# A change to a kernel

A Trainium2 kernel in raw Bass. Each change is traced through the code before it is run; then its result is given, and at the end why.

## The inputs

The reference program's inputs, by name, type and shape:

~~~text
L0_attn_hidden: float32 [4, 1024, 256]
L0_attn_Wq: float32 [256, 256]
L0_attn_Wk: float32 [256, 256]
L0_attn_Wv: float32 [256, 256]
L0_attn_Wo: float32 [256, 256]
L0_ffn_gate_w: float32 [8, 256]
L0_ffn_lb_bias: float32 [8]
L0_ffn_expert_gate_w: float32 [8, 128, 256]
L0_ffn_expert_up_w: float32 [8, 128, 256]
L0_ffn_expert_down_w: float32 [8, 256, 128]
L0_ffn_shared_gate_w: float32 [256, 256]
L0_ffn_shared_up_w: float32 [256, 256]
L0_ffn_shared_down_w: float32 [256, 256]
~~~

## The kernel

This version passes the check below. Parts that the changes do not touch are left out, as marked.

~~~python
from contextlib import ExitStack
import concourse.bass as bass
from concourse import mybir
F32 = mybir.dt.float32
F32R = mybir.dt.float32r
I32 = mybir.dt.int32
BF16 = mybir.dt.bfloat16
ALU = mybir.AluOpType
ACT = mybir.ActivationFunctionType
AX = mybir.AxisListType
P = 128
D = 256
# ... lines 13 to 20 left out
E = 8
# ... lines 22 to 35 left out
def layer(nc, x, wqkvo, wgate, bias, wffn, identity, consts, out):
    T = x.shape[0]
    NT = T // P
    NG = T // GT
    GPB = 1024 // GT
    XC = 8
    NS = wffn.shape[1] - E
# ... lines 43 to 45 left out
    EW = 4
    at, NCONST = constants(T)
    with ExitStack() as ctx:
        def sb(name, shape, dt=F32):
            return ctx.enter_context(nc.sbuf_tensor(name, shape, dt))
        def sem(name):
            return ctx.enter_context(nc.semaphore(name))
# ... lines 53 to 84 left out
        onesf = sb("onesf", [P, P])
# ... lines 86 to 88 left out
        wfraw = sb("wfraw", [P, NS + EW, 6 * P])
        cst = sb("cst", [P, NCONST])
        before = sb("before", [P, P], BF16)
# ... lines 92 to 104 left out
        counts = sb("counts", [P, 4, E])
        tile_e, tile_w = sb("tile_e", [P, NTS]), sb("tile_w", [P, NTS])
        tile_ei, tile_row = sb("tile_ei", [P, NTS + 2], I32), sb("tile_row", [P, NTS], I32)
        zin = sb("zin", [P, 4, ZR])
        h1 = sb("h1", [P, 2, 2, P])
        dest_f, dest = sb("dest_f", [P, 4]), sb("dest", [P, 4], I32)
        bdflat = bd[:, :, :, :].rearrange("p a b c -> p (a b c)")
        wF = [bdflat[:, h * 8192:h * 8192 + (E + NS) * 6 * P].rearrange("p (e c) -> p e c", e=E + NS) for h in range(2)]
        wAflat = wA[:, :, :, :, :].rearrange("p a w k c -> p (a w k c)")
        raw_of = [wfraw[:, NS + e, :] for e in range(EW)] + [
            f(wAflat[:, c:c + 6 * P]) for c in (0, 6 * P, 2048, 2048 + 6 * P)]
        z1 = wAflat[:, 0:2 * 2 * D].rearrange("p (b a c) -> p b a c", b=2, a=2)
        hT = wAflat[:, 2048:2048 + 2 * 2 * P].rearrange("p (b a c) -> p b a c", b=2, a=2)
        ps = ctx.enter_context(nc.psum_tensor("ps", [P, 8, 512], F32))
        S = [ps[:, 2 * i:2 * i + 2, :] for i in range(2)]
        yo = wfraw[:, :, :].rearrange("p e c -> p (e c)")[:, 0:4 * D].rearrange("p (b c) -> p b c", b=4)
        hf = o[:, 0, :, :].rearrange("p b c -> p (b c)").rearrange("p (e c) -> p e c", e=2)
        sg = y
        hh = [bdflat[:, 8192 * e + 7680:8192 * (e + 1)].rearrange("p (a c) -> p a c", a=2) for e in range(NS)]
        ya = [v[:, :, :, :, :].rearrange("p a t h c -> p (a t h c)")[:, 0:K * TPG * D].rearrange(
            "p (j t d) -> p j t d", j=K, t=TPG) for v in (vt, vm)]
        ya += [wfraw[:, :, :].rearrange("p e c -> p (e c)")[:, c:c + K * TPG * D].rearrange(
            "p (j t d) -> p j t d", j=K, t=TPG) for c in (4 * D, 4 * D + K * TPG * D)]
        table = [probs[:, i, 0:NTS * E].rearrange("p (t e) -> p t e", e=E) for i in range(2)]
        esc = probs[:, 0, 640:640 + NT * E].rearrange("p (t e) -> p t e", e=E)
        token_sum = probs[:, 0, 896:896 + NT]
        wsum = probs[:, 1, 640:640 + E]
        few = probs[:, 1, 704:704 + E * NT].rearrange("p (e k) -> p e k", e=E)
        def const(name):
            return cst[:, at[name][0]:at[name][0] + at[name][1]]
        kTflat = kT[:, :, :, :, :, :].rearrange("p a b k c q -> p (a b k c q)")
        s_zt = [sem(f"zT_loaded_{i}") for i in range(5)]
        zt_places = [qy[:, 0], qy[:, 1]] + [flat[:, c:c + 2 * KT * GT].rearrange("p (a k c) -> p a k c", a=2, k=KT)
                                            for flat, c in ((kTflat, 0), (kTflat, 1024), (wAflat, 3072))]
        zt_order = [g % 2 for g in range(GA)] + [(g - GA) % 5 for g in range(GA, NG)]
        zt_of = [(zt_places[n], s_zt[n], 16 * (zt_order[:g].count(n) + 1)) for g, n in enumerate(zt_order)]
        PV, RT, BANK_A, BANK_B = 4, 5, 6, 7
        pv = ps[:, PV, 0:HPT * 2 * VC].rearrange("p (a b) -> p a b", a=HPT)
        s_x = [sem(f"x_loaded_{i}") for i in range(XC)]
        s_w2 = sem("weights_vo_loaded")
        s_w = sem("weights_loaded")
        s_id, s_const = sem("identity_loaded"), sem("constants_loaded")
        s_wcp = sem("weights_copied")
        s_wf = sem("ffn_weights_loaded")
        s_pool = sem("pool_setup")
        s_setup = sem("constants_ready")
        s_v1 = sem("ones_beside_v")
        s_wA = sem("attention_weights_split")
        s_wAl = sem("attention_weights_lo")
        s_bd0 = sem("bd_zeroed")
        s_bn = [sem(f"bn_stats_{i}_ready") for i in range(2)]
        s_st = [sem(f"mean_var_{i}_ready") for i in range(2)]
        s_ve = [sem(f"var_eps_{i}_ready") for i in range(2)]
        s_rs = [sem(f"rstd_{i}_ready") for i in range(2)]
        s_yz = [sem("y_ready"), sem("z_ready")]
        s_yTp, s_yTh, s_yTl = sem("yT_in_psum"), sem("yT_hi"), sem("yT_lo")
        s_qp, s_qh, s_ql = sem("q_in_psum"), sem("q_hi"), sem("q_lo")
        s_kp, s_kh, s_kl = sem("k_in_psum"), sem("k_hi"), sem("k_lo")
        s_vp, s_v = sem("v_in_psum"), sem("v_copied")
        s_halo = sem("key_halo_copied")
        s_bd = [sem("bd_loaded_0"), sem("bd_loaded_1")]
        s_S, s_R, s_RT = sem("scores_in_psum"), sem("block_maxima"), sem("maxima_transposed")
        s_nm, s_nh, s_nl = sem("neg_max"), sem("neg_max_hi"), sem("neg_max_lo")
        s_mr = [sem("mrow_loaded_0"), sem("mrow_loaded_1")]
        s_M, s_P = sem("scores_shifted"), sem("probs_ready")
        s_pv, s_rd, s_o = sem("pv_in_psum"), sem("denominators"), sem("o_ready")
        s_oTp, s_oTh, s_oTl = sem("oT_in_psum"), sem("oT_hi"), sem("oT_lo")
        s_wo, s_x2 = sem("attention_out_in_psum"), sem("x2_ready")
        s_zTp, s_zTh, s_zTl = sem("zT_in_psum"), sem("zT_hi"), sem("zT_lo")
        s_lgp, s_lg = sem("logits_in_psum"), sem("logits_ready")
        s_zst = sem("zT_stored")
        s_tok = sem("tokens_numbered")
        s_rk, s_cum, s_sl, s_ix, s_sc = (sem("ranking_step"), sem("places_in_psum"), sem("slot_step"),
                                         sem("slots_ready"), sem("rows_scattered"))
        s_cnt, s_fo, s_fill, s_tab, s_tw = (sem("counts_in_psum"), sem("fill_places"), sem("tiles_filled"),
                                            sem("tile_table"), sem("tile_weights"))
        s_zin, s_ysc = [sem(f"rows_loaded_{i}") for i in range(4)], [sem(f"rows_out_{i}") for i in range(4)]
        s_T, s_zh, s_zl = sem("rows_transposed"), sem("rows_hi"), sem("rows_lo")
        s_g1, s_s1, s_h1 = sem("tile_gate_up"), sem("tile_silu"), sem("tile_hidden")
        s_hT, s_hTh, s_hTl = sem("hidden_transposed"), sem("hiddenT_hi"), sem("hiddenT_lo")
        s_d1, s_y1, s_ds, s_df = sem("tile_out"), sem("tile_scaled"), sem("tile_places"), sem("tile_places_float")
        s_ya = [sem(f"expert_rows_{i}") for i in range(4)]
        s_yy, s_cb = sem("expert_rows_together"), sem("expert_rows_added")
        s_wG = sem("router_weights_split")
        s_esc = sem("router_scores")
        s_rt, s_cs, s_tot = sem("routing_step"), sem("column_sums"), sem("totals_in_psum")
# ... lines 191 to 195 left out
        w_copy = nc.dram_tensor("w_copy", (P, E - EW, 6 * P), F32, kind="Internal").ap()
# ... lines 197 to 199 left out
        def wait_apart(eng, s, value):
            if not isinstance(value, int):
                value = eng.to_reg(value)
                eng.wait_ge(s_w, 16)
            eng.wait_ge(s, value)
        def after(eng, s, value):
            if not isinstance(value, int) or value > 0:
                eng.wait_ge(s, value)
        def sweep(eng, step, prologue, epilogue):
            prologue()
            for g in range(4):
                step(g, g // 2, g % 2, min(g, 3), 2)
            with eng.Fori(2, NG // 2 - 1) as i:
                step(2 * i, i, 0, 3, 2)
                step(2 * i + 1, i, 1, 3, 2)
            step(NG - 2, NG // 2 - 1, 0, 3, 1)
            step(NG - 1, NG // 2 - 1, 1, 3, 0)
            epilogue()
        def sweep_tiles(eng, tile, begin=None):
            def eight(q, first, last):
                if begin:
                    begin(q)
                for m in range(8):
                    tile(q, m, first, last)
            eight(0, True, False)
            with eng.Fori(1, NTS // 8 - 1) as q:
                eight(q, False, False)
            eight(NTS // 8 - 1, False, True)
        def later(q, m, d):
            return 8 * q + m + d, 2 * q + (m + d) // 4, (m + d) % 4
        XPC = NT // XC
        with nc.Block() as block:
            @block.sync
            def _(eng):
                xv = x.rearrange("(t p) d -> p t d", p=P)
                eng.dma_start(xs[:, 0:XPC, :], xv[:, 0:XPC, :]).then_inc(s_x[0], 16)
                eng.dma_start(identf[:, :], identity).then_inc(s_id, 16)
                eng.dma_start(wraw[:, 0:1024], wqkvo[:, 0:1024]).then_inc(s_w, 16)
                eng.dma_start(wraw[:, 1024:2048], wqkvo[:, 1024:2048]).then_inc(s_w2, 16)
                eng.dma_start(graw[:, :, :], wgate).then_inc(s_const, 16)
                eng.dma_start(biasb[:, :], bias.partition_broadcast(P)).then_inc(s_const, 16)
                eng.dma_start(cst[:, :], consts).then_inc(s_const, 16)
# ... lines 242 to 256 stand in the diff
                        eng.dma_start(
                            f(bd[HD * h:HD * h + HD, par, :, WIN * h:WIN * h + WIN]),
                            f(qT[HD * h:HD * h + HD, :, :, :]).rearrange("p a k (b c) -> p (a k b) c", c=WIN)
                        ).then_inc(s_bd[par], 16)
                def load_mrow(b, pb):
                    eng.wait_ge(s_nl, b + 1)
                    eng.dma_start(f(mrow[:, pb, :]).rearrange("h (a c) -> h a c", c=32),
                                  f(negs[:, pb, :])).then_inc(s_mr[pb], 16)
                def store_zt(G):
                    eng.wait_ge(s_zTl, G + 1)
                    eng.wait_ge(s_zTh, G + 1)
                    dst = zT_dram[G] if isinstance(G, int) else zT_dram[bass.ds(G, 1), :, :].rearrange("o p c -> p (o c)")
                    eng.dma_start(dst, f(zT[:, :, :, :]).rearrange("p a k c -> p (a k c)")).then_inc(s_zst, 16)
                def step(g, half, par, old, ahead):
# ... lines 271 to 277 stand in the diff
                            eng.wait_ge(s_wcp, 16 * (E - EW))
                            eng.dma_start(raw_of[EW + n], w_copy[:, n, :]).then_inc(s_wf, 16)
                        if n == 0 and ahead:
                            if old == 0:
                                eng.wait_ge(s_bd0, 3)
                            eng.wait_ge(s_ql, g + 2)
                            eng.wait_ge(s_qh, g + 2)
                            load_bd(g + 1, 1 - par, range(0, 5))
                        if n == 1 and ahead:
                            load_bd(g + 1, 1 - par, range(5, 8))
                        if n == 2 and old >= 2:
                            store_zt(g - 2)
                def prologue():
                    eng.wait_ge(s_bd0, 2)
                    eng.wait_ge(s_ql, 1)
                    eng.wait_ge(s_qh, 1)
                    load_bd(0, 0, range(8))
                    load_mrow(0, 0)
                def epilogue():
                    eng.wait_ge(s_S, BPG * NG)
                    eng.wait_ge(s_zst, 32)
                    for g in range(2):
                        eng.dma_start(f(qy[:, g, :, :, :]).rearrange("p a k c -> p (a k c)"), zT_dram[g]).then_inc(s_zt[g], 16)
                    store_zt(NG - 2)
                    store_zt(NG - 1)
                    eng.wait_ge(s_zst, 16 * NG)
                sweep(eng, step, prologue, epilogue)
                eng.wait_ge(s_setup, 1)
                eng.wait_ge(s_fo, 1)
                for e in range(E):
                    row = eng.value_load(fill_at[0:1, e:e + 1], min_val=0, max_val=E * REGION - P)
                    eng.dma_start(z_slots[bass.ds(row, P), :], fill[:, :]).then_inc(s_fill, 16)
                eng.dma_start(z_slots[E * REGION:E * REGION + P, :], fill[:, :]).then_inc(s_fill, 16)
                eng.wait_ge(s_fill, 16 * (E + 1))
                eng.wait_ge(s_sc, 64 * NG)
                eng.wait_ge(s_tab, 1)
                row_regs = [eng.alloc_register(f"row_{m}") for m in range(8)]
                def rows_of(q):
                    eng.load(row_regs, tile_row[0:1, bass.ds(8 * q, 8)])
                def load_rows(q8, m8, first, last):
                    t, q, m = later(q8, m8, 0)
                    row = eng.snap(row_regs[m8], min_val=0, max_val=E * REGION)
                    read = (t - 3, 2 * (t - 3)) if isinstance(t, int) else (eng.to_reg(t - 3), eng.to_reg(2 * (t - 3)))
                    after(eng, s_T, read[0])
                    after(eng, s_df, read[1])
                    eng.dma_start(zin[:, m, :], z_slots[bass.ds(row, P), :]).then_inc(s_zin[m], 16)
# ... lines 324 to 345 left out
            def _(eng):
# ... lines 347 to 365 left out
                chain(eng.memset(onesf[:, :], 1.0))
# ... lines 367 to 378 left out
                chain(eng.tensor_copy(before[:, :], const("before")))
# ... lines 380 to 403 left out
                def expert_lo(e):
                    eng.wait_ge(s_wFh, e + 1)
                    eng.tensor_tensor(wF[1][:, e, :], raw_of[e], f(wF[0][:, e, :]), ALU.subtract).then_inc(s_wFl, 1)
# ... lines 407 to 435 left out
            def _(eng):
# ... lines 437 to 441 left out
                def bank(n):
                    return ps[:, n, :].rearrange("p (a c) -> p a c", a=2)
# ... lines 444 to 485 left out
                def maxima_T(b, n):
# ... lines 487 to 489 left out
                    eng.transpose(ps[0:32, RT, 0:P], rmax[:, (n or 0) % 2, :], identf[:, :]).then_inc(s_RT, 1)
# ... lines 491 to 506 left out
                def oT_of(G, par):
                    eng.wait_ge(s_o, 2 * BPG * (G + 1))
                    for n in range(BPG):
                        mm = eng.transpose(ps[:, BANK_B, n * P:(n + 1) * P], o[:, par, n, :], identf[:, :])
                    mm.then_inc(s_oTp, 1)
                def wo_of(G):
                    eng.wait_ge(s_oTl, G + 1)
                    for t in range(TPG):
                        for c in range(2):
                            mm = product(bank(BANK_B)[:, t, :], lambda a: oT[:, a, c, 2 * t:2 * t + 2, :].rearrange("p b q -> p (b q)"),
                                         lambda b: wA[:, b, 3, c, :], c == 0, c == 1)
                    mm.then_inc(s_wo, 1)
                def zT_of(G, par):
                    eng.wait_ge(s_x2, TPG * (G + 1))
                    eng.wait_ge(s_yz[1], TPG * (G + 1))
                    transposes(z[:, par], BANK_B, s_zTp)
                def logits_of(G):
                    eng.wait_ge(s_zTl, G + 1)
                    for t in range(TPG):
                        for k in range(KT):
                            for a in range(2):
                                mm = eng.matmul(ps[:, BANK_B, 16 * t:16 * t + 16], zT[:, a, k, t * P:(t + 1) * P],
# ... lines 529 to 531 left out
                def places_of(G):
                    eng.wait_ge(s_rk, 10 * G + 8)
                    one = [sel[:, bass.ds(TPG * G + t, 1), :].rearrange("p o e -> p (o e)") for t in range(TPG)]
                    out = [ps[:, RT, 256 + E * t:256 + E * (t + 1)] for t in range(TPG)]
# ... lines 536 to 591 left out
                def prologue():
# ... lines 593 to 596 left out
                    k_of(0, BANK_B)
# ... lines 598 to 615 left out
                                         lambda b: zt_of[g][0][:, b, k, :], k == 0, k == KT - 1)
                    mm.then_inc(s_gu, 1)
                def down(i):
                    e = i % NS
                    eng.wait_ge(s_hl, i + 1)
                    after(eng, s_acc, i - 1)
                    for t in range(TPG):
                        mm = product(bank(2 + e)[:, t, :], lambda a: hh[e][:, a, t * P:(t + 1) * P],
                                     lambda b: wF[b][:, E + e, 4 * P:6 * P], True, True)
                    mm.then_inc(s_yd, 1)
                def epilogue():
                    eng.wait_ge(s_nm, BPG * NG)
                    places_of(NG - 3)
                    pv_of(BPG * NG - 1, 1, BPG - 1, True)
                    eng.wait_ge(s_wSl, 1)
                    gate_up(0)
                    eng.wait_ge(s_zTl, NG - 1)
                    oT_of(NG - 1, 1)
                    gate_up(1)
                    wo_of(NG - 1)
                    down(0)
                    eng.wait_ge(s_x2, TPG * NG)
                    logits_of(NG - 2)
                    gate_up(2)
                    eng.wait_ge(s_lg, NG - 1)
                    zT_of(NG - 1, 1)
                    eng.wait_ge(s_ix, NG - 2)
                    places_of(NG - 2)
                    down(1)
                    gate_up(3)
                    logits_of(NG - 1)
                    down(2)
                    gate_up(4)
                    eng.wait_ge(s_ix, NG - 1)
                    places_of(NG - 1)
                    down(3)
                    gate_up(5)
                    eng.wait_ge(s_ix, NG)
                    eng.matmul(ps[:, RT, 288:288 + E], onesb[:, :], seen[:, :], start=True, stop=True).then_inc(s_cnt, 1)
                sweep(eng, step, prologue, epilogue)
# ... lines 656 to 664 stand in the diff
                def weights(e, a, c0, c1):
                    return wF[a][:, bass.ds(e, 1), c0:c1].rearrange("p o c -> p (o c)")
                def rows_T(t, q, m):
                    eng.wait_ge(s_zin[m], 16 * (q + 1))
                    after(eng, s_zl, t - 1)
                    for k in range(KT):
                        mm = eng.transpose(ps[:, 4 + m % 2, k * P:(k + 1) * P], zin[:, m, k * P:(k + 1) * P], identf[:, :])
                    mm.then_inc(s_T, 1)
                def tile_gate_up(t, q, m, reg):
                    e = eng.snap(expert_regs[reg], min_val=0, max_val=E - 1)
                    eng.wait_ge(s_zl, t + 1)
                    after(eng, s_h1, t - 1)
                    for k in range(KT):
                        mm = product(ps[:, m % 2, 0:2 * P], lambda a: z1[:, m % 2, a, k * P:(k + 1) * P],
                                     lambda b: weights(e, b, 2 * k * P, 2 * (k + 1) * P), k == 0, k == KT - 1)
# ... lines 680 to 685 stand in the diff
                    e = eng.snap(expert_regs[reg], min_val=0, max_val=E - 1)
                    eng.wait_ge(s_hTl, t + 1)
                    if isinstance(t, int) and t < 2:
                        eng.wait_ge(s_acc, NS * GA - 1 + t)
                    after(eng, s_y1, t - 1)
                    product(ps[:, 2 + m % 2, 0:D], lambda a: hT[:, m % 2, a, :],
                            lambda b: weights(e, b, 4 * P, 6 * P), True, True).then_inc(s_d1, 1)
                def tile(q, m, first, last):
                    if not (last and m >= 6):
                        rows_T(*later(q, m, 2))
                    if not (last and m == 7):
                        tile_gate_up(*later(q, m, 1), m + 2)
# ... lines 698 to 704 stand in the diff
                eng.wait_ge(s_wFl, E)
                experts_of(0)
                tile_gate_up(0, 0, 0, 1)
                down(NS * GA - 1)
                eng.wait_ge(s_hf, NS * GA)
                sweep_tiles(eng, tile, experts_of)
                eng.wait_ge(s_h1, NTS)
                gate_up(NS * GA)
                tile_down(NTS - 1, NTS // 4 - 1, 3, 8)
                eng.wait_ge(s_y1, NTS)
                for i in range(NS * GA, NS * NG):
                    if i + 1 < NS * NG:
                        gate_up(i + 1)
                    down(i)
            @block.scalar
            def _(eng):
                def flat(ap):
                    return ap.rearrange("p a k c -> p (a k c)")
                def hi_of(dst, src_bank, s_in, s_out, G):
                    eng.wait_ge(s_in, G + 1)
                    eng.copy(dst, ps[:, src_bank, :].rearrange("p (a c) -> p a c", a=2)).then_inc(s_out, 1)
                def v_copy(G, par):
                    if isinstance(G, int) and G == 0:
                        eng.wait_ge(s_v1, 3)
                    eng.wait_ge(s_vp, G + 1)
                    src = ps[:, BANK_A, :].rearrange("p (t h d) -> p t h d", t=TPG, h=H)
                    eng.copy(vt[:, par, :, :, 0:HD].rearrange("p t h d -> p (t h) d"),
                             src.rearrange("p t h d -> p (t h) d"))
                    eng.copy(vm[64:P, par, :, :, 0:HD].rearrange("p t h d -> p (t h) d"),
                             src[0:64].rearrange("p t h d -> p (t h) d"))
                    eng.copy(vm[0:64, par, 1, :, 0:HD], src[64:P, 0])
                    eng.copy(vm[0:64, 1 - par, 0, :, 0:HD], src[64:P, 1]).then_inc(s_v, 1)
                def k_hi(G, par, at=BANK_A):
                    hi_of(kT[:, par, 0, :, 1:BPG + 1, :].rearrange("p k b c -> p k (b c)"), at, s_kp, s_kh, G)
                def exp_of(b, n, first):
                    eng.wait_ge(s_M, b + 1)
                    if not (first and n < 2):
                        eng.wait_ge(s_pv, b - 1)
                    eng.activation(probs[:, n % 2, :], S[n % 2].rearrange("p a c -> p (a c)"), ACT.Exp,
                                   scale=HD ** -0.5).then_inc(s_P, 1)
                def oT_hi(G):
                    eng.wait_ge(s_oTp, G + 1)
                    eng.copy(oT[:, 0, :, :, :].rearrange("p c b q -> p b c q"),
                             ps[:, BANK_B, :].rearrange("p (b c q) -> p b c q", b=BPG, c=2)).then_inc(s_oTh, 1)
                def zT_hi(G, stored):
                    if stored:
                        eng.wait_ge(s_zst, 16 * G)
                    hi_of(zT[:, 0, :, :], BANK_B, s_zTp, s_zTh, G)
                def step(g, half, par, old, ahead):
                    for n in range(BPG):
                        if old == 0 and n == 0:
                            eng.wait_ge(s_wAl, 2)
                        if n == BPG - 1 and ahead == 0:
                            eng.wait_ge(s_wf, 16 * (1 + EW))
                            eng.wait_ge(s_S, BPG * NG)
                            eng.copy(wF[0][:, E:E + NS, :], wfraw[:, 0:NS, :]).then_inc(s_wSh, 1)
                        exp_of(BPG * g + n, n, old == 0)
                        if n == 0 and ahead:
                            hi_of(qT[:, 0, :, :], BANK_A, s_qp, s_qh, g + 1)
                        if n == 0 and old:
                            oT_hi(g - 1)
                        if n == 1 and ahead:
                            eng.wait_ge(s_kl, g + 1)
                            eng.copy(kT[:, 1 - par, :, :, 0, :].rearrange("p a k c -> p (a k) c"),
                                     f(kT[:, par, :, :, BPG, :]).rearrange("p a k c -> p (a k) c")).then_inc(s_halo, 1)
                            k_hi(g + 1, 1 - par)
                        if n == 2 and ahead:
                            v_copy(g + 1, 1 - par)
                        if n == 3 and ahead == 2:
                            hi_of(yT[:, 0, :, :], BANK_A, s_yTp, s_yTh, g + 2)
                        if n == 3 and old:
                            zT_hi(g - 1, old >= 2)
                def prologue():
                    for h in range(2):
                        eng.wait_ge((s_w, s_w2)[h], 16)
                        eng.copy(wA[:, 0, 2 * h:2 * h + 2, :, :].rearrange("p w k c -> p (w k c)"),
                                 wraw[:, h * 1024:(h + 1) * 1024]).then_inc(s_wA, 1)
                        if h == 0:
                            hi_of(yT[:, 0, :, :], BANK_A, s_yTp, s_yTh, 0)
                    hi_of(qT[:, 0, :, :], BANK_A, s_qp, s_qh, 0)
                    k_hi(0, 0, BANK_B)
                    v_copy(0, 0)
                    hi_of(yT[:, 0, :, :], BANK_A, s_yTp, s_yTh, 1)
                def silu_of(i):
                    eng.wait_ge(s_gu, i + 1)
                    after(eng, s_hf, i - 1)
                    eng.activation(sg[:, i % NS, :], ps[:, i % NS, 0:GT], ACT.Silu).then_inc(s_sg, 1)
                def hidden_hi_of(i):
                    eng.wait_ge(s_hf, i + 1)
                    after(eng, s_yd, i - 1)
                    eng.copy(hh[i % NS][:, 0, :], hf[:, i % NS, :]).then_inc(s_hh, 1)
                    g = i // NS
                    if i % NS == NS - 1:
                        later_groups = [n for n in range(g + 1, NG) if zt_order[n] == zt_order[g]][:1]
                        for n in later_groups:
                            eng.dma_start(f(zt_of[n][0]), zT_dram[n].rearrange("p (a k c) -> p a k c", a=2, k=KT)
                                          ).then_inc(zt_of[n][1], 16)
                def expert_hi(e):
                    if e == EW:
                        eng.wait_ge(s_wf, 16 * (1 + E))
                    eng.copy(wF[0][:, e, :], raw_of[e]).then_inc(s_wFh, 1)
                def epilogue():
                    silu_of(0)
                    expert_hi(0)
                    oT_hi(NG - 1)
                    hidden_hi_of(0)
                    expert_hi(1)
                    silu_of(1)
                    hidden_hi_of(1)
                    expert_hi(2)
                    silu_of(2)
                    expert_hi(3)
                    zT_hi(NG - 1, True)
                    hidden_hi_of(2)
                    expert_hi(4)
                sweep(eng, step, prologue, epilogue)
                def rows_hi(t, q, m):
                    eng.wait_ge(s_T, t + 1)
                    after(eng, s_g1, t - 1)
                    eng.copy(z1[:, m % 2, 0, :], ps[:, 4 + m % 2, 0:D]).then_inc(s_zh, 1)
                for i in range(3, NS * GA):
                    silu_of(i)
                    if i == NS * GA - 1:
                        eng.wait_ge(s_wFl, E)
                        rows_hi(0, 0, 0)
                        rows_hi(1, 0, 1)
                    hidden_hi_of(i)
                    if i < E - 2:
                        expert_hi(i + 2)
                    if i == 4:
                        eng.wait_ge(s_rk, 10 * NG)
                        eng.activation(esc, logits[:, :, :], ACT.Sigmoid).then_inc(s_esc, 1)
                for n in range(2, 5):
                    g = GA + n
                    eng.dma_start(f(zt_of[g][0]), zT_dram[g].rearrange("p (a k c) -> p a k c", a=2, k=KT)
                                  ).then_inc(zt_of[g][1], 16)
                def silu(t, q, m):
                    eng.wait_ge(s_g1, t + 1)
                    after(eng, s_h1, t - 1)
                    eng.activation(h1[:, m % 2, 0, :], ps[:, m % 2, 0:P], ACT.Silu).then_inc(s_s1, 1)
                def hidden_hi(t, q, m):
                    eng.wait_ge(s_hT, t + 1)
                    after(eng, s_d1, t - 1)
                    eng.copy(hT[:, m % 2, 0, :], ps[:, 6 + m % 2, 0:P]).then_inc(s_hTh, 1)
                def scaled(t, q, m):
                    eng.wait_ge(s_d1, t + 1)
                    after(eng, s_ysc[m], 16 * q)
                    w = tile_w[:, t:t + 1] if isinstance(t, int) else tile_w[:, bass.ds(t, 1)]
                    eng.activation(yo[:, m, :], ps[:, 2 + m % 2, 0:D], ACT.Copy, scale=w).then_inc(s_y1, 1)
# ... lines 854 to 862 left out
                eng.wait_ge(s_tw, 1)
# ... lines 864 to 869 left out
            def _(eng):
                def lo_of(dst, hi, src_bank, s_in, s_out, G):
                    eng.wait_ge(s_in, G + 1)
                    eng.tensor_tensor(dst, ps[:, src_bank, :].rearrange("p (a c) -> p a c", a=2), f(hi),
# ... lines 874 to 877 left out
                def oT_lo(G):
                    eng.wait_ge(s_oTh, G + 1)
                    eng.tensor_tensor(oT[:, 1, :, :, :].rearrange("p c b q -> p b c q"),
                                      ps[:, BANK_B, :].rearrange("p (b c q) -> p b c q", b=BPG, c=2),
# ... lines 882 to 890 left out
                def normalise(which, G, par=0, sent=False):
# ... lines 892 to 894 left out
                    for t in range(TPG):
                        eng.tensor_scalar((y, z[:, par])[which][:, t, 0:D],
                                          xs[:, bass.ds(TPG * G + t, 1), :].rearrange("p o d -> p (o d)"),
                                          mv[:, which, t, 0:1], rstd[:, which, t:t + 1], ALU.subtract, ALU.mult
# ... lines 899 to 905 left out
                def neg_max(b, n):
                    eng.wait_ge(s_RT, b + 1)
                    eng.tensor_reduce(negm[:, n % 2, :], ps[0:32, RT, 0:P].rearrange("p (g q) -> p q g", g=4), AX.X,
# ... lines 909 to 914 left out
                def o_of(b, par, n):
# ... lines 916 to 919 left out
                    for c in range(2):
                        sl = slice(64 * c, 64 * c + 64)
                        eng.wait_ge(s_rd, 2 * b + c + 1)
                        eng.tensor_tensor(o[sl, par, n, :].rearrange("p (a d) -> p a d", d=HD),
                                          pv[sl, :, VC * c:VC * c + HD],
                                          rden[sl, :].unsqueeze(2).to_broadcast([64, HPT, HD]),
                                          ALU.mult).then_inc(s_o, 1)
                def residual(G):
                    eng.wait_ge(s_wo, G + 1)
                    for t in range(TPG):
                        xt = xs[:, bass.ds(TPG * G + t, 1), :].rearrange("p o d -> p (o d)")
                        eng.tensor_tensor(xt, xt, ps[:, BANK_B, t * D:(t + 1) * D], ALU.add).then_inc(s_x2, 1)
                    wait_apart(eng, s_x2, TPG * (G + 1))
                def logits_add(G):
                    eng.wait_ge(s_lgp, G + 1)
                    eng.tensor_reduce(logits[:, bass.ds(TPG * G, TPG), :],
                                      ps[:, BANK_B, 0:32].rearrange("p (t a e) -> p t e a", t=2, a=2), AX.X,
                                      ALU.add).then_inc(s_lg, 1)
                def link(ins, value):
                    ins.then_inc(s_rk, 1)
                    eng.wait_ge(s_rk, value)
                def comparisons(G):
# ... lines 942 to 946 left out
                    link(eng.tensor_tensor(lg, lg, biasb[:, :].unsqueeze(1).to_broadcast([P, TPG, E]), ALU.add), 10 * G + 1)
                    eng.tensor_tensor(cmp_gt[:, :, :, :], other, own, ALU.is_gt).then_inc(s_rk, 1)
                    link(eng.tensor_tensor(cmp_eq[:, :, :, :], other, own, ALU.is_equal), 10 * G + 3)
                    link(eng.tensor_tensor(cmp_eq[:, :, :, :], cmp_eq[:, :, :, :], lower, ALU.mult), 10 * G + 4)
                def ranks(G):
                    link(eng.tensor_tensor(cmp_gt[:, :, :, :], cmp_gt[:, :, :, :], cmp_eq[:, :, :, :], ALU.add), 10 * G + 5)
                    link(eng.tensor_reduce(rank[:, :, :], cmp_gt[:, :, :, :], AX.X, ALU.add), 10 * G + 6)
# ... lines 954 to 958 left out
                def first_expert(G, par):
                    eng.wait_ge(s_rk, 10 * G + 8)
                    link(eng.tensor_tensor(cmp_gt[:, :, 0, :], chosen[:, 0, :, :],
                                           const("expert").unsqueeze(1).to_broadcast([P, TPG, E]), ALU.mult), 10 * G + 9)
                    link(eng.tensor_reduce(z[:, par, :, D + 1], cmp_gt[:, :, 0, :], AX.X, ALU.add), 10 * G + 10)
# ... lines 964 to 967 left out
                def places(G, par):
                    eng.wait_ge(s_cum, G + 1)
                    eng.tensor_tensor(slots[:, :, :], ps[:, RT, 256:256 + TPG * E].rearrange("p (t e) -> p t e", e=E),
# ... lines 971 to 974 left out
                    eng.tensor_tensor(slot_of[:, :, :, :], slots[:, :, :].unsqueeze(1).to_broadcast([P, K, TPG, E]),
                                      chosen[:, :, :, :], ALU.mult).then_inc(s_sl, 1)
# ... lines 977 to 982 left out
                def step(g, half, par, old, ahead):
                    for n in range(BPG):
# ... lines 985 to 1010 left out
                        if n == 0:
                            if ahead:
                                lo_of(qT[:, 1, :, :], qT[:, 0, :, :], BANK_A, s_qh, s_ql, g + 1)
                            if ahead == 2:
                                for c in (1,) if old == 0 else range(2, XC) if old == 2 else ():
# ... lines 1016 to 1029 left out
                        if n == 3:
                            if ahead == 2:
                                lo_of(yT[:, 1, :, :], yT[:, 0, :, :], BANK_A, s_yTh, s_yTl, g + 2)
                            if old:
                                lo_of(zT[:, 1, :, :], zT[:, 0, :, :], BANK_B, s_zTh, s_zTl, g - 1)
                def prologue():
# ... lines 1036 to 1053 left out
                    k_lo(0, 0, BANK_B)
# ... lines 1055 to 1063 left out
                def hidden_of(i):
# ... lines 1065 to 1067 left out
                    eng.tensor_tensor(hf[:, e, :], sg[:, e, :], ps[:, e, GT:2 * GT], ALU.mult).then_inc(s_hf, 1)
                def accumulate(i):
# ... lines 1070 to 1073 left out
                    eng.tensor_tensor(xg, xg, ps[:, 2 + e, :], ALU.add).then_inc(s_acc, 1)
# ... lines 1075 to 1078 left out
                def epilogue():
# ... lines 1080 to 1086 left out
                    statistics(1, NG - 1)
                    accumulate(0)
                    logits_add(NG - 2)
                    hidden_lo_of(1)
                    hidden_of(2)
                    normalise(1, NG - 1, 1, True)
                    routing(NG - 2, 0)
                    lo_of(zT[:, 1, :, :], zT[:, 0, :, :], BANK_B, s_zTh, s_zTl, NG - 1)
                    places(NG - 2, 0)
                    accumulate(1)
                    hidden_lo_of(2)
                    hidden_of(3)
                    logits_add(NG - 1)
                    routing(NG - 1, 1)
                    accumulate(2)
                    hidden_lo_of(3)
                    hidden_of(4)
                    places(NG - 1, 1)
                sweep(eng, step, prologue, epilogue)
                count = [0]
                def link(ins):
                    count[0] += 1
                    ins.then_inc(s_rt, 1)
                    eng.wait_ge(s_rt, count[0])
                tokens, tiles, tiles_end, mean_w = (counts[:, i, :] for i in range(4))
                def over_tiles(ap):
                    return ap.unsqueeze(1).to_broadcast([P, NTS, E])
                def count_tiles():
                    eng.wait_ge(s_cnt, 1)
                    eng.wait_ge(s_pv, BPG * NG)
                    link(eng.tensor_copy(tokens, ps[:, RT, 288:288 + E]))
                    eng.tensor_tensor(fill_at[:, :], tokens, const("region"), ALU.add).then_inc(s_fo, 1)
                    link(eng.tensor_tensor(few, tokens.unsqueeze(2).to_broadcast([P, E, NT]),
                                           const("tile_rows").unsqueeze(1).to_broadcast([P, E, NT]), ALU.is_gt))
                    link(eng.tensor_reduce(tiles, few, AX.X, ALU.add))
                    link(eng.tensor_tensor(few[:, :, 0:E], tiles.unsqueeze(1).to_broadcast([P, E, E]),
                                           const("upto").rearrange("p (e f) -> p e f", e=E), ALU.mult))
                    link(eng.tensor_reduce(tiles_end, few[:, :, 0:E], AX.X, ALU.add))
                def tile_table():
                    link(eng.tensor_tensor(table[0], const("tile").unsqueeze(2).to_broadcast([P, NTS, E]),
                                           over_tiles(tiles_end), ALU.is_ge))
# ... lines 1128 to 1133 stand in the diff
                    link(eng.tensor_tensor(tile_w[:, :], tile_w[:, :], table[0][:, :, 0], ALU.add))
                    link(eng.memset(tile_ei[:, :], 0))
                    link(eng.tensor_scalar(tile_ei[:, 1:NTS + 1], tile_e[:, :], 1.0 * (E - 1), None, ALU.min))
                    link(eng.tensor_scalar(tile_row[:, :], tile_w[:, :], 1.0 * E * REGION, None, ALU.min))
                    eng.memset(h1[:, 0, 0, 0:1], 0.0).then_inc(s_tab, 1)
                def token_weights():
                    eng.wait_ge(s_esc, 1)
                    link(eng.tensor_tensor(esc, esc, sel[:, :, :], ALU.mult))
                    link(eng.tensor_reduce(token_sum, esc, AX.X, ALU.add))
                def weight_sums():
                    link(eng.tensor_scalar(token_sum, token_sum, 1e-8, None, ALU.add))
                    link(eng.reciprocal(token_sum, token_sum))
                    link(eng.tensor_tensor(esc, esc, token_sum.unsqueeze(2).to_broadcast([P, NT, E]), ALU.mult))
                    eng.tensor_reduce(wsum, esc.rearrange("p t e -> p e t"), AX.X, ALU.add).then_inc(s_cs, 1)
                def mean_weights():
# ... lines 1149 to 1161 stand in the diff
                                      ALU.subtract).then_inc(s_zl, 1)
                def destinations(t, q, m):
                    eng.wait_ge(s_zin[m], 16 * (q + 1))
                    ef = tile_e[:, t:t + 1] if isinstance(t, int) else tile_e[:, bass.ds(t, 1)]
                    eng.tensor_scalar(dest_f[:, m:m + 1], zin[:, m, D + 1:D + 2], ef, 1.0 * T,
                                      ALU.not_equal, ALU.mult).then_inc(s_df, 1)
                    eng.wait_ge(s_df, 2 * t + 1)
                    eng.tensor_tensor(dest_f[:, m:m + 1], dest_f[:, m:m + 1], zin[:, m, D:D + 1], ALU.add).then_inc(s_df, 1)
                for i in range(4, NS * GA):
                    if i > 4:
                        hidden_of(i)
                    if i == NS * GA - 1:
                        for t in range(2):
                            rows_lo(t, 0, t)
                            destinations(t, 0, t)
                        hidden_lo_of(i)
                    accumulate(i - 1)
                    if i < NS * GA - 1:
                        hidden_lo_of(i)
                    if i in between:
                        between[i]()
                def hidden(t, q, m):
                    eng.wait_ge(s_s1, t + 1)
                    after(eng, s_hT, t - 1)
                    eng.tensor_tensor(h1[:, m % 2, 1, :], h1[:, m % 2, 0, :], ps[:, m % 2, P:2 * P], ALU.mult).then_inc(s_h1, 1)
                def hidden_lo(t, q, m):
                    eng.wait_ge(s_hTh, t + 1)
                    eng.tensor_tensor(hT[:, m % 2, 1, :], ps[:, 6 + m % 2, 0:P], f(hT[:, m % 2, 0, :]),
                                      ALU.subtract).then_inc(s_hTl, 1)
                def destinations_int(t, q, m):
                    eng.wait_ge(s_df, 2 * t + 2)
                    after(eng, s_ysc[m], 16 * q)
                    eng.tensor_copy(dest[:, m:m + 1], dest_f[:, m:m + 1]).then_inc(s_ds, 1)
                def tile(q, m, first, last):
                    if not (last and m >= 6):
                        rows_lo(*later(q, m, 2))
                        destinations(*later(q, m, 2))
                    if not (last and m == 7):
                        hidden(*later(q, m, 1))
                    hidden_lo(*later(q, m, 0))
# ... lines 1202 to 1221 left out
def kernel(**inputs):
# ... lines 1223 to 1256 left out
    arrays = {
# ... lines 1258 to 1261 left out
        "wffn": np.stack(ffn, 1),
# ... lines 1263 to 1272 left out
~~~

## The check

Each version is built for the chip and then run in the instruction-level simulator with its race detector on. The run must end, and the outputs must be finite and agree with the reference within bounds. A version can fail by a data race, a semaphore race, a deadlock, NaN or inf, wrong values, a read of memory that it has not written, or a refusal by the build. The simulator fills memory that was never written with NaN and refuses most reads of bytes that still belong to an earlier tile. The race detector takes semaphore waits and drains, with what follows from them, as order. Queue order serves between TensorE's matmuls and transposes, except in the row-tile case below; on another engine it does not order a compute instruction's write after an earlier compute instruction's read, whatever the distance. It also counts as data races, when nothing orders them, two engines on one PSUM bank and 32-partition quadrant, reads included; two matmuls from different row tiles of one tiling mode into one bank and quadrant; and two Pool instructions in which different Q7 cores both read or both write the same 16 partitions, the cores being counted from each operand's start partition. A wait on an engine's compute instruction covers its earlier compute instructions. Most reads of SBUF or PSUM bytes last written under another tensor's name are refused, padding included.

## Change 1, to the kernel above

~~~diff
--- before.py
+++ after.py
@@ -242,15 +242,17 @@
                 def load_x(i):
                     eng.dma_start(xs[:, i * XPC:(i + 1) * XPC, :],
                                   xv[:, i * XPC:(i + 1) * XPC, :]).then_inc(s_x[i], 16)
-                load_x(1)
+                for i in range(1, 5):
+                    load_x(i)
                 def load_in_step(g, n):
-                    if g < 2 and 4 * g + n + 2 < XC:
-                        load_x(4 * g + n + 2)
-                    if g == 1 and n == 2:
+                    if g < 2 and n >= 2 and 3 + 2 * g + n < XC:
+                        load_x(3 + 2 * g + n)
+                    if (g, n) == (1, 3):
                         eng.dma_start(wfraw[:, 0:NS, :], wffn[:, E:E + NS, :]).then_inc(s_wf, 16)
-                    if g == 2:
-                        eng.dma_start(w_copy[:, n, :], wffn[:, EW + n, :]).then_inc(s_wcp, 16)
-                    if g == 3:
+                    if g in (2, 3) and n >= 2:
+                        c = 2 * (g - 2) + n - 2
+                        eng.dma_start(w_copy[:, c, :], wffn[:, EW + c, :]).then_inc(s_wcp, 16)
+                    if g == NG - 2:
                         eng.dma_start(wfraw[:, NS + n, :], wffn[:, n, :]).then_inc(s_wf, 16)
                 def load_bd(g, par, heads):
                     for h in heads:
@@ -271,7 +273,7 @@
                     for n in range(BPG):
                         if ahead or n < BPG - 1:
                             load_mrow(BPG * g + n + 1, (n + 1) % 2)
-                        if isinstance(g, int) and g < 4:
+                        if isinstance(g, int):
                             load_in_step(g, n)
                         if ahead == 0:
                             eng.wait_ge(s_vp, NG)
@@ -656,9 +658,9 @@
                 for i in range(4, NS * GA - 2):
                     down(i)
                     gate_up(i + 2)
-                    if i == 8:
+                    if i == 9:
                         eng.wait_ge(s_cs, 1)
-                        eng.matmul(ps[:, PV, 0:E], onesf[:, :], wsum, start=True, stop=True).then_inc(s_tot, 1)
+                        eng.matmul(ps[:, BANK_B, 0:E], onesf[:, :], wsum, start=True, stop=True).then_inc(s_tot, 1)
                 expert_regs = [eng.alloc_register(f"expert_{m}") for m in range(10)]
                 def experts_of(q):
                     eng.load(expert_regs, tile_ei[0:1, bass.ds(8 * q, 10)])
@@ -680,6 +682,8 @@
                     mm.then_inc(s_g1, 1)
                 def hidden_T(t, q, m):
                     eng.wait_ge(s_h1, t + 1)
+                    if isinstance(t, int) and t == 1:
+                        eng.wait_ge(s_tw, 1)
                     after(eng, s_hTl, t - 1)
                     eng.transpose(ps[:, 6 + m % 2, 0:P], h1[:, m % 2, 1, :], identf[:, :]).then_inc(s_hT, 1)
                 def tile_down(t, q, m, reg):
@@ -698,7 +702,6 @@
                     hidden_T(*later(q, m, 0))
                     if not (first and m == 0):
                         tile_down(*later(q, m, -1), m)
-                eng.wait_ge(s_tw, 1)
                 rows_T(0, 0, 0)
                 rows_T(1, 0, 1)
                 down(NS * GA - 2)
@@ -1128,6 +1131,7 @@
                     link(eng.tensor_reduce(tile_e[:, :], table[0], AX.X, ALU.add))
                     link(eng.tensor_tensor(table[0], table[0], over_tiles(tiles), ALU.mult))
                     link(eng.tensor_reduce(tile_w[:, :], table[0], AX.X, ALU.add))
+                def tile_places():
                     link(eng.tensor_tensor(tile_w[:, :], const("tile"), tile_w[:, :], ALU.subtract))
                     link(eng.tensor_scalar(table[0][:, :, 0], tile_e[:, :], 1.0 * REGION, None, ALU.mult))
                     link(eng.tensor_scalar(tile_w[:, :], tile_w[:, :], 1.0 * P, None, ALU.mult))
@@ -1149,13 +1153,14 @@
                     eng.wait_ge(s_tot, 1)
                     link(eng.tensor_scalar(mean_w, tokens, 1.0, None, ALU.max))
                     link(eng.reciprocal(mean_w, mean_w))
-                    link(eng.tensor_tensor(mean_w, mean_w, ps[:, PV, 0:E], ALU.mult))
+                    link(eng.tensor_tensor(mean_w, mean_w, ps[:, BANK_B, 0:E], ALU.mult))
                 def tile_weights():
                     link(eng.tensor_tensor(table[1], tile_e[:, :].unsqueeze(2).to_broadcast([P, NTS, E]),
                                            over_tiles(const("expert")), ALU.is_equal))
                     link(eng.tensor_tensor(table[1], table[1], over_tiles(mean_w), ALU.mult))
                     eng.tensor_reduce(tile_w[:, :], table[1], AX.X, ALU.add).then_inc(s_tw, 1)
-                between = {4: count_tiles, 5: tile_table, 6: token_weights, 7: weight_sums, 8: mean_weights, 9: tile_weights}
+                between = {4: count_tiles, 5: tile_table, 6: tile_places, 7: token_weights, 8: weight_sums, 9: mean_weights,
+                           10: tile_weights}
                 def rows_lo(t, q, m):
                     eng.wait_ge(s_zh, t + 1)
                     eng.tensor_tensor(z1[:, m % 2, 1, :], ps[:, 4 + m % 2, 0:D], f(z1[:, m % 2, 0, :]),
~~~

### Trace

1. The hunks in order.
   - load_x: x chunks 1 to 4 are issued up front and the rest in steps 0 and 1. The shared FFN load moves to (1,3), the w_copy copies to steps 2 and 3 at n >= 2, and the `wfraw[:, NS + n]` loads from step 3 to step NG-2.
   - step on sync: the guard `g < 4` becomes any int.
   - Totals matmul on TensorE: i==8 becomes i==9, bank PV (4) becomes BANK_B (7).
   - hidden_T: t==1 gains a wait on s_tw.
   - The s_tw wait before rows_T(0) is removed.
   - tile_table is split, with the second half as tile_places.
   - mean_weights reads bank 7.
   - The `between` entries shift, with tile_weights at 10.

2. Are all x chunks loaded once? Up front 1, 2, 3, 4. With `3 + 2 * g + n < XC`: g=0 gives n=2 -> 5 and n=3 -> 6; g=1 gives n=2 -> 7, and n=3 -> 8 is refused. Chunk 0 was loaded earlier. Each has its own s_x[i], so no count changes. Each chunk is issued no later than step 1, and the printed vector condition `range(2, XC) if old == 2` belongs to step 2. Closed.

3. w_copy: g=2 gives c=0,1; g=3 gives c=2,3. That is four DMAs and s_wcp = 64 = 16*(E-EW) with E=8, EW=4. Sync waits for the full 64 before it reads w_copy. Closed by the full count.

4. The int guard. sweep passes ints 0..3, then registers in Fori, then ints NG-2 and NG-1. The Fori(2, NG//2-1) needs NG of at least 8 to make a trip, so NG-2 is then 6 or more and meets neither 2 nor 3. Step NG-1 matches no branch. The four loads are issued once, at n=0..3.

5. s_wf arithmetic: 16 at (1,3), 64 in step NG-2, then 64 from raw_of[EW+n] in step NG-1. Scalar waits for 80 at n==3 of step NG-1 and for 144 at expert_hi(4). The five older DMAs precede the four newer ones on the sync queue, so the issue order matches the intended count.

6. Can the wait for 80 be met by raw_of[EW] while `wfraw[:, NS+3]` is in flight? In step NG-1, n=0, sync issues load_mrow, waits s_vp for NG and s_wcp for 64, and issues raw_of[EW+0]. None of these waits names s_wf. The Trainium skill's page on DMA says completion is not FIFO per issuing engine and warns about two DMAs in flight on one semaphore. Before the change the same wait also had no s_wf wait in front of the later increments, but many blocks lay between. Now NS+3 and EW+0 lie close together. On the silicon rule the doubt stays. For the check, it turns on whether increments from one DMA queue count as ordered, which the printed lines do not settle. The older code already depended on some such ordering.

7. Who writes wfraw late, and does anyone use it earlier? yo and the last two ya views alias it, but yo is written in scaled during the tile sweep. The first read of wfraw[:, 0:NS] is scalar's copy after 80, and raw_of[0..3] follow on scalar. The later load leaves no early reader in the printed lines.

8. NS: wF needs (E+NS)*768 elements below hh at 7680, so NS is at most 2; the two-way views make it 2. The old i==8 had to lie in range(4, NS*GA-2), so NS*GA >= 11, and being even, >= 12. Then i==9 is in range, and vector's range(4, NS*GA) holds 10. No callback is dropped.

9. Bank 7 at the new matmul. The last earlier readers are zT_hi(NG-1), the matching lo_of, and logits_add(NG-1), the vector ones in the vector epilogue. The lo_of waits on s_zTh, so it covers scalar's read. TensorE waits s_cs >= 1, incremented in weight_sums at vector i=8, which comes after all of them. Operands are fp32 SBUF with a PSUM output of 8 columns, as before. Closed.

10. Bank 7 afterwards. mean_weights reads it at vector i=9 under s_tot. The next TensorE writer is hidden_T(1), bank 6+1, now behind s_tw, whose increment comes after the linked reads. hidden_T(0) writes bank 6, whose old vector and scalar readers ended in the sweep. Closed by the new wait.

11. What did the removed wait protect? rows_T(0) writes bank 4, whose totals reader is gone; pv readers belong to the finished sweep. rows_T(1) writes bank 5, read by count_tiles at vector i=4. experts_of(0) reads tile_ei, written by tile_places at vector i=6. TensorE's s_cs wait at i=9 lies after both on vector, and each write of tile_ei there is linked. Closed by `eng.wait_ge(s_cs, 1)`.

12. Split table: tile_w ends i=5 holding the linked reduction. At i=6, hidden_of, accumulate and hidden_lo_of touch hf, xs and hh, none being tile_w, tile_e or table[0]. esc starts at column 640 of probs, above table. tile_places then ends with s_tab. token_weights follows at 7. Closed.

13. Deadlock, with NS*GA=12. TensorE i=9: down(9) needs s_hl 10, given by hidden_lo_of(9) before mean_weights waits. gate_up(11) needs a group-5 load, which scalar issues after i=7. s_cs comes from vector i=8, so s_tot follows. Vector i=10 needs gate_up(10), issued at TensorE i=8, and accumulate(9) needs down(9); both are issued. s_tw then fires.
    - rows_T(0) needs zin, which needs s_tab from i=6.
    - Vector i=11 needs rows_hi(0), which scalar gives after silu(11).
    - Scalar's own s_tw wait comes after its loop.
    No cycle. A larger GA only adds trips after these.

14. Weighing. The bank move, the removed wait and the split are each closed by named waits. The riskiest new access is hidden_T(1) on bank 7, closed by `eng.wait_ge(s_tw, 1)`. The open point is the partial wait s_wf >= 80, with later increments now close behind; if it failed it would be a semaphore race. The forecast is a pass, with that reservation.

Verdict before the run: it passes the check (chance of passing: 70 in 100).

### Result

The version failed with a semaphore race.

~~~text
SemaphoreRace: Activation (I-5513) waits for semaphore $118 ffn_weights_loaded >= 80, which can be met by SP (I-276) (incremented it to 80) and also by SP (I-286) (incremented it to 112): on hardware the wait may pass after either.
~~~

## Trying a fix

Step 6's open doubt is the fault. I-5513 is the scalar wait for 80; SP's I-276 is the `wfraw[:, NS + n]` load at n=3, and I-286, reaching 112, is `raw_of[EW + 1]`. Sync must await 80 before its first `raw_of` load, ordering all four later increments.

~~~diff
--- before.py
+++ after.py
@@ -278,4 +278,6 @@
                         if ahead == 0:
                             eng.wait_ge(s_vp, NG)
+                            if n == 0:
+                                eng.wait_ge(s_wf, 16 * (1 + EW))
                             eng.wait_ge(s_wcp, 16 * (E - EW))
                             eng.dma_start(raw_of[EW + n], w_copy[:, n, :]).then_inc(s_wf, 16)
~~~

The new wait counts all five earlier loads, 16 + 64 = 80. The four later increments then follow the counted ones, so the scalar wait is safe even if it passes late. The five loads need nothing that sync issues afterwards, so no deadlock arises, and the final count stays 144. The remaining risk is another fault behind this one, perhaps in the moved totals matmul or the later `s_tw` wait; the trace closes both, so a pass is likely. Chance of passing: 85 in 100.

The patched version passed the check.

The run confirms that holding SP until the first five loads land clears the reported race and that nothing behind it fails the check; the patched version was not run on a chip. The patch cures the fault and keeps the whole change. In step NG-1 sync issues its first `load_mrow` and then nothing more until those loads land. "Sync must await 80" is too strong, as a separate semaphore for the last four loads would also keep them out of the count.

## Why change 1 failed

For a wait for at least a count of DMA increments that may still be in flight, an uncounted increment is safe only when it is ordered after the wait or after the increments that the wait counted. The check's text makes a semaphore race a failure, and the Trainium skill's DMA page says that DMAs in flight on one semaphore can fill each other's count.

The partial wait on `s_wf` alone does not prove that the load of `wfraw[:, NS + 3]`, which `expert_hi(3)` copies, has landed. No chip run shows harm.

The trace in hindsight. Step 6 found the pair and then let it go: "The older code already depended on some such ordering". It noted that "many blocks lay between" without asking what those blocks ordered. It also said that the printed lines do not settle whether increments from one DMA queue count as ordered, but nothing is ordered across the DMA engines over which a DMA's packets may be spread. The order has to come from a wait.

In the passing kernel the four loads were issued at g == 3. Sync then went through many waits on results such as `s_nl` before the first `raw_of` load. That version passed.

After the change, only one further `load_mrow`, with its wait on `s_nl`, and the waits on `s_vp` and `s_wcp` stand between the load of NS+3 and `raw_of[EW]`. None of them waits for that load to land.

Step 5 offered that "the issue order matches the intended count", but issue order is not completion order. Step 14 named the right fault and still ranked it below a pass.

To carry over. When DMA loads move later and share a semaphore with loads that follow, take each wait below the final total and find what orders every later increment after that wait, or after the increments that it counts. If nothing does, add such an order or give the later loads their own semaphore.
